# Attention edge-type penalties split between the Scalar and Vector engines, with the penalty's sign moved into the bf16 matmul operand

A Trainium2 kernel in raw Bass, reviewed for correctness before it was run.

## The reference

~~~python
import numpy as np
import jax
import jax.numpy as jnp
def _softmax(x, axis=-1):
    return jax.nn.softmax(x, axis=axis)
def _gelu(x):
    return jax.nn.gelu(x, approximate=True)
def _silu(x):
    return jax.nn.silu(x)
def _sigmoid(x):
    return jax.nn.sigmoid(x)
def _layernorm(x, axis=-1, eps=1e-05):
    m = jnp.mean(x, axis=axis, keepdims=True)
    v = jnp.var(x, axis=axis, keepdims=True)
    return (x - m) / jnp.sqrt(v + eps)
def _scatter_add(tgt, idx, src, axis=0):
    return tgt.at[idx].add(src)
def _segment_sum(src, seg, n):
    return jax.ops.segment_sum(src, seg, n)
kernel_name = 'mk_adj_ffn_d1_adj_r2_1a37ab'
def setup_inputs(seed: int=0):
    np.random.seed(seed)
    _w = jnp.asarray
    def _rec_inputs():
        import jax
        import jax.numpy as jnp
        _gk = jax.random.key(seed)
        x = -0.0002422 + 1 * jax.random.normal(jax.random.fold_in(_gk, 1), (128, 128, 128), jnp.float32)
        _a = jax.random.bernoulli(jax.random.fold_in(_gk, 2), 0.125, (128, 128, 128))
        _a = jnp.logical_or(_a, jnp.swapaxes(_a, -1, -2))
        _a = jnp.logical_or(_a, jnp.eye(128, dtype=bool))
        adj = _a.astype(jnp.int32)
        return (x, adj)
    x, adj = _rec_inputs()
    def _L0_gnn_setup():
        import jax, jax.numpy as jnp
        import numpy as np
        NEG_INF = -9000000000000000.0
        LEAKY_SLOPE = 0.2
        key = jax.random.key(seed)
        k1, k2, k3, k4, k5, k6 = jax.random.split(key, 6)
        B, N, D = (256, 200, 128)
        hidden = jax.random.normal(k1, (B, N, D), dtype=jnp.float32)
        adj = jax.random.randint(k2, (B, N, N), 0, 5, dtype=jnp.int32)
        a0 = jax.random.normal(k3, (D,), dtype=jnp.float32)
        a1 = jax.random.normal(k4, (D,), dtype=jnp.float32)
        a2 = jax.random.normal(k5, (D,), dtype=jnp.float32)
        a3 = jax.random.normal(k6, (D,), dtype=jnp.float32)
        return {'hidden': hidden, 'adj': adj, 'a0': a0, 'a1': a1, 'a2': a2, 'a3': a3}
    _L0_gnn_all = _L0_gnn_setup()
    _L0_gnn_in = {k: v for k, v in _L0_gnn_all.items() if k in ('a0', 'a1', 'a2', 'a3')}
    del _L0_gnn_all
    def _L0_ffn_setup():
        import jax, jax.numpy as jnp
        import numpy as np
        D_MODEL = 128
        N_EXPERTS = 16
        HIDDEN = 256
        SCALE = 0.02
        key = jax.random.key(seed)
        ks = jax.random.split(key, 5)
        x = jax.random.normal(ks[0], (4, 4096, D_MODEL), dtype=jnp.float32)
        gate_w = jax.random.normal(ks[1], (D_MODEL, N_EXPERTS), dtype=jnp.float32) * SCALE
        gate_b = jnp.zeros((N_EXPERTS,), dtype=jnp.float32)
        w1 = jax.random.normal(ks[2], (N_EXPERTS, D_MODEL, HIDDEN), dtype=jnp.float32) * SCALE
        w2 = jax.random.normal(ks[3], (N_EXPERTS, D_MODEL, HIDDEN), dtype=jnp.float32) * SCALE
        w3 = jax.random.normal(ks[4], (N_EXPERTS, HIDDEN, D_MODEL), dtype=jnp.float32) * SCALE
        return {'x': x, 'gate_w': gate_w, 'gate_b': gate_b, 'w1': w1, 'w2': w2, 'w3': w3}
    _L0_ffn_all = _L0_ffn_setup()
    _L0_ffn_in = {k: v for k, v in _L0_ffn_all.items() if k in ('gate_w', 'gate_b', 'w1', 'w2', 'w3')}
    del _L0_ffn_all
    return {'x': x, 'adj': adj, 'L0_gnn_a0': _L0_gnn_in['a0'], 'L0_gnn_a1': _L0_gnn_in['a1'], 'L0_gnn_a2': _L0_gnn_in['a2'], 'L0_gnn_a3': _L0_gnn_in['a3'], 'L0_ffn_gate_w': _L0_ffn_in['gate_w'], 'L0_ffn_gate_b': _L0_ffn_in['gate_b'], 'L0_ffn_w1': _L0_ffn_in['w1'], 'L0_ffn_w2': _L0_ffn_in['w2'], 'L0_ffn_w3': _L0_ffn_in['w3']}
def reference(x, adj, L0_gnn_a0, L0_gnn_a1, L0_gnn_a2, L0_gnn_a3, L0_ffn_gate_w, L0_ffn_gate_b, L0_ffn_w1, L0_ffn_w2, L0_ffn_w3):
    import jax
    import jax.numpy as jnp
    def _L0_gnn_ref(hidden, adj, a0, a1, a2, a3):
        import jax, jax.numpy as jnp
        import numpy as np
        NEG_INF = -9000000000000000.0
        LEAKY_SLOPE = 0.2
        def edge_score(a):
            s = jnp.einsum('bid,bjd->bij', hidden * a, hidden)
            return jax.nn.leaky_relu(s, LEAKY_SLOPE)
        e0, e1, e2, e3 = (edge_score(a0), edge_score(a1), edge_score(a2), edge_score(a3))
        alpha = jnp.where(adj == 1, e0, NEG_INF)
        alpha = jnp.where(adj == 2, e1, alpha)
        alpha = jnp.where(adj == 3, e2, alpha)
        alpha = jnp.where(adj == 4, e3, alpha)
        alpha = jax.nn.softmax(alpha, axis=-1)
        return jnp.matmul(alpha, hidden)
    def _L0_ffn_ref(x, gate_w, gate_b, w1, w2, w3):
        import jax, jax.numpy as jnp
        import numpy as np
        D_MODEL = 128
        N_EXPERTS = 16
        HIDDEN = 256
        SCALE = 0.02
        n_experts = w1.shape[0]
        logits = jnp.einsum('bsd,de->bse', x, gate_w) + gate_b
        probs = jax.nn.softmax(logits, axis=-1)
        top_probs, top_idx = jax.lax.top_k(probs, 2)
        top_probs = top_probs / jnp.sum(top_probs, axis=-1, keepdims=True)
        dispatch = jnp.sum(jax.nn.one_hot(top_idx, n_experts, dtype=x.dtype) * top_probs[..., None], axis=-2)
        h1 = jnp.einsum('bsd,edh->bseh', x, w1)
        h2 = jnp.einsum('bsd,edh->bseh', x, w2)
        hidden = jax.nn.silu(h1) * h2
        expert_out = jnp.einsum('bseh,eho->bseo', hidden, w3)
        return jnp.einsum('bseo,bse->bso', expert_out, dispatch)
    x = x + _L0_gnn_ref(_layernorm(x, axis=-1), adj, L0_gnn_a0, L0_gnn_a1, L0_gnn_a2, L0_gnn_a3)
    x = x + _L0_ffn_ref(_layernorm(x, axis=-1), L0_ffn_gate_w, L0_ffn_gate_b, L0_ffn_w1, L0_ffn_w2, L0_ffn_w3)
    return x
_drawn_inputs = setup_inputs
def setup_inputs(seed=0):
    import zlib
    import numpy as np
    out = dict(_drawn_inputs(seed))
    spreads = {'L0_ffn_gate_b': (0.0, 0.8)}
    factors = {'L0_ffn_gate_w': 8.0, 'L0_ffn_w1': 8.0, 'L0_ffn_w2': 8.0, 'L0_ffn_w3': 8.0}
    for name, (base, spread) in spreads.items():
        noise = np.random.default_rng([zlib.crc32(name.encode()), seed]).standard_normal(out[name].shape)
        drawn = base * np.exp(spread * noise) if base else spread * noise
        out[name] = jnp.asarray(drawn.astype(out[name].dtype))
    for name, factor in factors.items():
        out[name] = (out[name] * factor).astype(out[name].dtype)
    return out
~~~

## The kernel before

This version passed the check below.

Parts that the change does not touch are left out, as marked.

~~~python
import concourse.bass as bass
from concourse import mybir
from contextlib import ExitStack
import math
def gnn_then_moe(nc: bass.Bass, x, adj, a0, a1, a2, a3, gate_w, gate_b, w1, w2, w3, out):
    f32, bf16, i32, u32, u16 = (mybir.dt.float32, mybir.dt.bfloat16, mybir.dt.int32, mybir.dt.uint32,
                                mybir.dt.uint16)
    ALU, ACT, AX = mybir.AluOpType, mybir.ActivationFunctionType, mybir.AxisListType.X
    ds = bass.ds
    P = 128
    B, N, D = x.shape
    E, _, H = w1.shape
    K = 4
    T = 4
    G = B // T
    C = T * D
    TOP = 2
    EPS = 1e-5
    SLOPE = 0.2
    NEG_INF = -9e15
    TOKENS = B * N
    HC = H // P
    ROW = D + 6
    ROW2 = ROW + D
    RSTD, SHIFT, G0, SLOT1, G1, DEST = range(D, ROW)
    GATE = [G0, G1]
    W2 = 2 * P
    EW = 2 * H + HC * D
    UNIT = 1024
    AREA = 18 * UNIT
    IDLE = AREA - 3 * W2
    ROWS = E // 2 * AREA
    UP = 2 * H
    S = 12
    SURE = (TOKENS - E * (W2 - 1)) // W2
    PAIRS = TOKENS // W2 - SURE
    TILES = SURE + E // 2 + PAIRS
    TURNS_EACH = TILES // S
    BITS = 18
    MARK = 1 << BITS
    NOWHERE = 1 << 26
    EARLY = G - 6
    EARLY_TURNS = (EARLY * T * P - E * (W2 - 1)) // W2 // S
    LAST = 5
    FREE = 3
    LISTS = 12
    PADS = LISTS + 5
# ... lines 48 to 54 left out
    TILE = wholes[:first] + spread(mixed[:-LAST], spread(lones, wholes[first:])) + mixed[-LAST:]
    COPIES = [sum({"whole": 1, "lone": 0, "mixed": 2}[TILE[i][0]] for i in range(j % S, j + 1, S))
              for j in range(TILES)]
    HB, SB, XQ = 4, 6, 6
    T2 = 2 * T
    first_list = nc.dram_tensor("first_list", (ROWS, ROW), f32, kind="Internal").ap()
    second_list = nc.dram_tensor("second_list", (ROWS, ROW2), f32, kind="Internal").ap()
    x_v = x.rearrange("b n d -> n b d")
    adj_v = adj.rearrange("b n m -> n b m")
    table_row = nc.dram_tensor("table_row", (P, TOP), i32, kind="Internal").ap()
    out_rows = out.rearrange("b n d -> (b n) d")
    ctx = ExitStack()
    with ctx:
        def sb(name, shape, dt=f32):
            return ctx.enter_context(nc.sbuf_tensor(name, shape, dt))
        def pb(name, shape, dt=f32):
            return ctx.enter_context(nc.psum_tensor(name, shape, dt))
        def sem(name):
            return ctx.enter_context(nc.semaphore(name))
        X = sb("X", [P, XQ, C])
        wts = sb("wts", [P, E * EW])
        ident = sb("ident", [P, P])
        late = sb("late", [P, S * 2 * UP])
        attn = late[:, FREE * 2 * UP:]
        hTa = attn[:, (2 * K + 6) * C:(3 * K + 6) * C].rearrange("p (k c) -> p k c", k=K), \
            attn[:, 0:K * C].rearrange("p (k c) -> p k c", k=K)
        score = attn[:, K * C:(K + 1) * C]
        prob = attn[:, (K + 1) * C:(K + 3) * C].rearrange("p (q c) -> p q c", q=2)
        adjt = attn[:, (K + 3) * C:(K + 5) * C].bitcast(i32).rearrange("p (q c) -> p q c", q=2)
        adjb = attn[:, (K + 5) * C:(K + 6) * C].bitcast(bf16)[:, 0:C]
        pen = attn[:, (K + 6) * C:(2 * K + 6) * C].bitcast(bf16).rearrange("p (q k c) -> p q k c", q=2, k=K)
        identb = sb("identb", [P, P], bf16)
        stats = sb("stats", [P, 2, 2, T, 3])
        veps = sb("veps", [P, 2, 2, T])
        norm = sb("norm", [P, 2, 2, T, 2])
        euler = sb("euler", [P, T2])
        minus_half = sb("minus_half", [P, 2, T])
        negmean = sb("negmean", [P, 2, T])
        h = sb("h", [P, HB, C])
        hT = sb("hT", [P, 2, C])
        acol = sb("acol", [P, K])
        probT = sb("probT", [P, C])
        negmax = sb("negmax", [P, 2, T])
        unused = sb("unused", [P, T])
        rowsum = sb("rowsum", [P, 2, T])
        rinv = sb("rinv", [P, 2, T])
        stage = sb("stage", [P, SB, T * ROW])
        x1T = sb("x1T", [P, C])
        mean = sb("mean", [P, P])
        gwc = sb("gwc", [P, E])
        scaled = sb("scaled", [P, T, E])
        gwt = sb("gwt", [P, E])
# ... lines 107 to 180 left out
        TURNS = 4
# ... lines 182 to 186 left out
        bank = [pb(f"bank{i}", [P, 512]) for i in range(4)]
        psS = pb("psS", [P, T, K * D])
        psT, psE, psO, psL = bank
        psG = [psS[:, 0, :], psS[:, 1, :]]
        psU = [psS[:, 2, :], psS[:, 3, :]]
        psX = [psT[:, 0:W2], psT[:, W2:2 * W2]]
        psY = [psO[:, 0:W2], psO[:, W2:2 * W2]]
        s_const = sem("s_const")
        s_const2 = sem("s_const2")
        s_base = sem("s_base")
        s_small = sem("s_small")
        s_x = [sem(f"s_xg{i}") for i in range(XQ)]
        s_adj = [sem(f"s_adj{i}") for i in range(2)]
        s_turn2 = sem("s_turn2")
        s_turn = sem("s_turn")
        s_w = sem("s_w")
        s_st1 = sem("s_st1")
        s_ve = sem("s_ve")
        s_rs = sem("s_rs")
        s_sh = sem("s_sh")
        s_neg = sem("s_neg")
        s_h = sem("s_h")
        s_hTp = sem("s_hTp")
        s_hT = sem("s_hT")
        s_hTa = sem("s_hTa")
        s_S = sem("s_S")
        s_adjb = sem("s_adjb")
        s_pen = sem("s_pen")
        s_sel = sem("s_sel")
        s_nm = sem("s_nm")
        s_leaky = sem("s_leaky")
        s_prob = sem("s_prob")
        s_probTp = sem("s_probTp")
        s_probT = sem("s_probT")
        s_O = sem("s_O")
        s_rinv = sem("s_rinv")
        s_x1 = sem("s_x1")
        s_st2 = sem("s_st2")
        s_x1Tp = sem("s_x1Tp")
        s_x1T = sem("s_x1T")
        s_wmean = sem("s_wmean")
        s_gwc = sem("s_gwc")
        s_scaled = sem("s_scaled")
        s_L = sem("s_L")
# ... lines 231 to 260 left out
        s_lone = sem("s_lone")
        s_par = sem("s_par")
        s_padded = [sem(f"s_padded{r}") for r in range(TOP)]
        s_in = [sem(f"s_in{i}") for i in range(S)]
        s_we = [sem(f"s_we{i}") for i in range(S)]
        s_xn = [sem(f"s_xn{i}") for i in range(TURNS)]
        s_xTp = [sem(f"s_xTp{i}") for i in range(TURNS)]
        s_xT = [sem(f"s_xT{i}") for i in range(TURNS)]
        s_G = [sem(f"s_G{i}") for i in range(TURNS)]
        s_U = [sem(f"s_U{i}") for i in range(TURNS)]
        s_silu = [sem(f"s_silu{i}") for i in range(TURNS)]
        s_hid = [sem(f"s_hid{i}") for i in range(TURNS)]
        s_Y = [sem(f"s_Y{i}") for i in range(TURNS)]
        s_y = [sem(f"s_y{i}") for i in range(TURNS)]
        s_z = [sem(f"s_z{i}") for i in range(S)]
        CONSTS = 11
        AT = 2 * T * E
        def stage_v(p):
            return stage[:, p, :].rearrange("p (t c) -> p t c", t=T)
        def stage_pair(j):
            return stage[:, ds(2 * j % SB, 2), :].rearrange("p a (t c) -> p (a t) c", t=T)
        def wait(eng, s, value):
            if not isinstance(value, int) or value > 0:
                eng.wait_ge(s, value)
        def wait_apart(eng, *waits):
            waits = [(s, v if isinstance(v, int) else eng.snap(v)) for s, v in waits]
            eng.wait_ge(s_const, CONSTS)
            for s, value in waits:
                wait(eng, s, value)
        LAST_LAG = 1
        def steps(body):
            for s in range(-1, G + LAST_LAG):
                body(s, lambda lag: 0 <= s - lag < G)
        def pair(s, lag):
            return (s - lag) // 2 if 0 < s - lag < G and (s - lag) % 2 else None
        def norms(s):
            return slice(0 if s + 1 < G else 1, 2 if 0 <= s - 4 < G else 1)
        def tiles(eng, body, ahead, r, turns=1, between=None):
            first, end = r * TILES, (r + 1) * TILES
            def fixed(j):
# ... lines 301 to 308 left out
                    body(n, u, lambda d: True)
            for j in range(last * S, end + 1):
                fixed(j)
        def wait_in(eng, n, u, d):
            wait(eng, s_in[(u + d) % S], (n + (u + d) // S + 1) * 32)
        def done(eng, sems, n, u, d):
            wait(eng, sems[(u + d) % TURNS], n * (S // TURNS) + (u + d) // TURNS + 1)
        block = ctx.enter_context(nc.Block())
        @block.sync
        def _(sp):
            def load_x(g):
                wait(sp, s_x1, g - XQ + 1)
                sp.dma_start(X[:, g % XQ, :].rearrange("p (t d) -> p t d", t=T),
                             x_v[:, ds(g * T, T), :]).then_inc(s_x[g % XQ], 16)
            def load_adj(g):
                wait(sp, s_adjb, g - 1)
                sp.dma_start(adjt[:, g % 2, :].rearrange("p (t d) -> p t d", t=T),
                             adj_v[:, ds(g * T, T), :]).then_inc(s_adj[g % 2], 16)
            def load_expert(e):
                sp.dma_start(wts[:, ds(e * EW, H)], w1[ds(e, 1), :, :].rearrange("e d h -> d (e h)")
                             ).then_inc(s_w, 16)
                sp.dma_start(wts[:, ds(e * EW + H, H)], w2[ds(e, 1), :, :].rearrange("e d h -> d (e h)")
                             ).then_inc(s_w, 16)
                sp.dma_start(wts[:, ds(e * EW + 2 * H, HC * D)].rearrange("p (c o) -> p c o", c=HC),
                             w3[ds(e, 1), :, :].rearrange("e (c p) o -> p (e c) o", p=P)).then_inc(s_w, 16)
            load_x(0)
            load_adj(0)
            load_x(1)
            for k, a in enumerate((a0, a1, a2, a3)):
                sp.dma_start(acol[:, k:k + 1], a.rearrange("(d o) -> d o", o=1)).then_inc(s_small, 16)
            sp.dma_start(gwt[:, :], gate_w).then_inc(s_small, 16)
# ... lines 340 to 366 left out
            LISTS = ((first_list, ROW), (second_list, ROW2))
# ... lines 368 to 421 left out
                sp.sem_inc(s_turn, 1)
            for j in range(S):
                load_tile(1, j)
            load_whole_turns(1, whole_word)
            sp.wait_ge(s_padded[1], (E + 1) * 16)
            for j in range(EARLY_TURNS * S, TILES):
                load_tile(1, j)
            for u in range(S):
                sp.wait_ge(s_z[u], 2 * TURNS_EACH * 32)
        @block.gpsimd
        def _(pool):
            nc.gpsimd.memset(ident[:, :], 0.0).then_inc(s_const2, 1)
            nc.gpsimd.memset(ones[:, :], 1.0).then_inc(s_const2, 1)
            nc.gpsimd.memset(minus_half[:, :, :], -0.5).then_inc(s_const, 1)
            nc.gpsimd.memset(before[:, :], 0.0).then_inc(s_const, 1)
            nc.gpsimd.memset(euler[:, :], math.e).then_inc(s_const, 1)
            nc.gpsimd.memset(zeroE[:, :], 0.0).then_inc(s_const, 1)
            nc.gpsimd.memset(padding[:, :, :], 0.0).then_inc(s_const2, 1)
            nc.gpsimd.iota(eiota[:, :], [[1, E]], base=0, channel_multiplier=0,
                           allow_small_or_imprecise_dtypes=True).then_inc(s_const, 1)
            nc.gpsimd.iota(tileno[:, :], [[0, 1]], base=0, channel_multiplier=1,
                           allow_small_or_imprecise_dtypes=True).then_inc(s_const, 1)
            nc.gpsimd.iota(entry[:, :], [[1, 3 * E]], base=0, channel_multiplier=0,
                           allow_small_or_imprecise_dtypes=True).then_inc(s_const2, 1)
            nc.gpsimd.iota(nine[:, :], [[9, E]], base=0, channel_multiplier=0,
                           allow_small_or_imprecise_dtypes=True).then_inc(s_const2, 1)
            nc.gpsimd.iota(odd[:, :], [[0, E // 2], [1, 2]], base=0, channel_multiplier=0,
                           allow_small_or_imprecise_dtypes=True).then_inc(s_const2, 1)
            nc.gpsimd.iota(dest[:, :], [[N, B]], base=0, channel_multiplier=1).then_inc(s_const, 1)
            nc.gpsimd.iota(parity_i[:, :], [[0, 1]], base=0, channel_multiplier=1).then_inc(s_par, 1)
            nc.gpsimd.memset(unit[:, :], 0.0).then_inc(s_const2, 1)
            pool.wait_ge(s_const2, 7)
            nc.gpsimd.memset(unit[0:1, :], float(UNIT)).then_inc(s_const, 1)
            nc.gpsimd.affine_select(out=ident[:, :], in_=ident[:, :], compare_op=ALU.not_equal, fill=1.0,
                                    base=0, pattern=[[-1, P]], channel_multiplier=1).then_inc(s_const, 1)
            nc.gpsimd.affine_select(out=lower[:, :], in_=ones[:, :], compare_op=ALU.is_gt, fill=0.0,
                                    base=0, pattern=[[1, P]], channel_multiplier=-1).then_inc(s_const, 1)
            nc.gpsimd.memset(padding[:, :, SLOT1:SLOT1 + 1].bitcast(i32), NOWHERE).then_inc(s_pad, 1)
            nc.gpsimd.memset(padding[:, :, DEST:DEST + 1].bitcast(i32), NOWHERE).then_inc(s_pad, 1)
            nc.gpsimd.memset(takensum[:, :], 0.0).then_inc(s_const, 1)
            def places_and_norms(g):
                wait(pool, s_scat[g % SB], g // SB * (T * 16))
                pool.wait_ge(s_sh, g + 6)
                nc.gpsimd.tensor_copy(stage_v(g % SB)[:, :, DEST].bitcast(i32), dest[:, ds(g * T, T)]
                                      ).then_inc(s_dest, 1)
                nc.gpsimd.tensor_copy(stage_v(g % SB)[:, :, RSTD:SHIFT + 1], norm[:, g % 2, 1, :, :]
                                      ).then_inc(s_dest, 1)
            def norms_of(s):
                ln, b = norms(s), s % 2
                wait(pool, s_st1, min(s + 2, G))
                wait(pool, s_st2, s - 3)
                nc.gpsimd.tensor_scalar(veps[:, b, ln, :], stats[:, b, ln, :, 2], 1.0 / D, EPS, ALU.mult, ALU.add
                                        ).then_inc(s_ve, 1)
                wait(pool, s_sh, s + 1)
                nc.gpsimd.tensor_scalar(negmean[:, ln, :], stats[:, b, ln, :, 1], -1.0, None, ALU.mult
                                        ).then_inc(s_neg, 1)
                pool.wait_ge(s_ve, s + 2)
                wait(pool, s_h, min(s, G))
                wait(pool, s_scaled, s - 5)
                wait(pool, s_dest, 2 * (s - 6) + 2)
                nc.gpsimd.tensor_tensor(norm[:, b, ln, :, 0], veps[:, b, ln, :], minus_half[:, ln, :],
                                        ALU.pow).then_inc(s_rs, 1)
                pool.wait_ge(s_rs, s + 2)
                pool.wait_ge(s_neg, s + 2)
                nc.gpsimd.tensor_tensor(norm[:, b, ln, :, 1], negmean[:, ln, :], norm[:, b, ln, :, 0], ALU.mult
                                        ).then_inc(s_sh, 1)
            def second_gate(j):
                grp = stage_pair(j)
                pool.wait_ge(s_g1, j + 1)
                nc.gpsimd.tensor_tensor(grp[:, :, G1], e2[:, j % 2, :], grp[:, :, G0], ALU.mult).then_inc(s_g2, 1)
            def send(g):
                pool.wait_ge(s_dest, 2 * g + 2)
                pool.wait_ge(s_slot, g // 2 + 1)
                pool.wait_ge(s_g2, g // 2 + 1)
                for t in range(T):
                    pool.indirect_dma_start(
                        first_list[:, :], bass.IndirectOffsetOnAxis(ap=slot[:, g % SB, t:t + 1], axis=0),
                        stage_v(g % SB)[:, t, :], None).then_inc(s_scat[g % SB], 16)
            def step(s, on):
                if on(5):
# ... lines 502 to 507 left out
            def ratio(j):
                pool.wait_ge(s_gap, j + 1)
                wait(pool, s_g2, j - 1)
                nc.gpsimd.tensor_tensor(e2[:, j % 2, :], euler[:, :], gap[:, j % 2, :], ALU.pow).then_inc(s_e2p, 1)
            steps(step)
            places_and_norms(G - 4)
# ... lines 514 to 536 left out
            def first_out(n, u, on):
                if on(-1):
# ... lines 539 to 541 left out
                    for k in range(2):
                        pool.indirect_dma_start(
                            second_list[:, :],
                            bass.IndirectOffsetOnAxis(ap=xin[:, u, k, SLOT1:SLOT1 + 1].bitcast(i32), axis=0),
                            xin[:, u, k, :], None, bounds_check=ROWS - 1, oob_is_err=False
                        ).then_inc(s_z[u], 16)
            def second_out(n, u, on):
                if on(-1):
# ... lines 550 to 552 left out
                    for k in range(2):
                        pool.indirect_dma_start(
                            out_rows[:, :],
                            bass.IndirectOffsetOnAxis(ap=xin[:, u, k, DEST:DEST + 1].bitcast(i32), axis=0),
                            xin[:, u, k, 0:D], None, bounds_check=TOKENS - 1, oob_is_err=False
                        ).then_inc(s_z[u], 16)
            tiles(pool, first_out, 0, 0, 1, last_groups)
# ... lines 560 to 563 left out
        def _(act):
            act.wait_ge(s_const, CONSTS)
            nc.scalar.activation(unused[:, :], minus_half[:, 0, :], ACT.Exp)
            def ratio(j):
# ... lines 568 to 570 left out
            def weights(g):
# ... lines 572 to 574 left out
                for t in range(T):
                    c = slice(t * D, (t + 1) * D)
                    last = nc.scalar.activation(prob[:, p, c], prob[:, p, c], ACT.Exp, bias=negmax[:, p, t:t + 1],
                                                accum_out=rowsum[:, p, t:t + 1])
                last.then_inc(s_prob, 1)
            def turned_weights(g):
                act.wait_ge(s_probTp, g + 1)
                wait(act, s_O, g)
                nc.scalar.activation(probT[:, :], psO[:, :], ACT.Copy).then_inc(s_probT, 1)
            def turned_rows(g):
                act.wait_ge(s_x1Tp, g + 1)
                wait(act, s_L, g)
                nc.scalar.activation(x1T[:, :], psE[:, :], ACT.Copy).then_inc(s_x1T, 1)
            def step(s, on):
                b = s % 2
                if on(0):
                    act.wait_ge(s_adj[s % 2], (s // 2 + 1) * 16)
                    wait(act, s_pen, s)
                    nc.scalar.activation(adjb, adjt[:, s % 2, :], ACT.Copy).then_inc(s_adjb, 1)
                if pair(s, 6) is not None:
                    ratio(pair(s, 6))
                if s == 0:
                    act.wait_ge(s_small, 6 * 16)
                if on(0):
                    act.wait_ge(s_hTp, s + 1)
                    wait(act, s_S, s - 1)
                    nc.scalar.activation(hT[:, s % 2, :], psT[:, :], ACT.Copy)
                    for k in range(K):
                        last = nc.scalar.activation(hTa[s % 2][:, k, :], psT[:, :], ACT.Copy, scale=acol[:, k:k + 1])
                    last.then_inc(s_hT, 1)
                if on(2):
                    weights(s - 2)
                if on(-1):
                    g = s + 1
                    act.wait_ge(s_sh, s + 2)
                    wait(act, s_O, g - HB + 1)
                    for t in range(T):
                        last = nc.scalar.activation(h[:, g % HB, t * D:(t + 1) * D], X[:, g % XQ, t * D:(t + 1) * D],
                                                    ACT.Identity, scale=norm[:, b, 0, t, 0:1],
                                                    bias=norm[:, b, 0, t, 1:2])
                    last.then_inc(s_h, 1)
                if on(2):
# ... lines 617 to 621 left out
            def tile(r, n, u, on):
# ... lines 623 to 632 left out
                if on(2) and r == 0:
                    k = (u + 2) % S
                    wait_in(act, n, u, 2)
                    for t in range(2):
                        last = nc.scalar.activation(xin[:, k, t, ROW:ROW2], xin[:, k, t, 0:D], ACT.Identity,
                                                    scale=xin[:, k, t, RSTD:RSTD + 1], bias=xin[:, k, t, SHIFT:SHIFT + 1])
                    last.then_inc(s_xn[k % TURNS], 1)
            def pad(r, rows, width, e):
# ... lines 641 to 670 left out
        def _(dve):
            v = nc.vector
            def constants():
                dve.wait_ge(s_const, CONSTS)
                for r in range(TOP):
                    v.tensor_scalar(sign[:, r, 0, :], odd[:, :], -2.0, 1.0, ALU.mult, ALU.add).then_inc(s_base, 1)
                v.scalar_tensor_tensor(up[:, :], odd[:, :], float(AREA // UNIT // 2 - 1), nine[:, :], ALU.mult, ALU.add
                                       ).then_inc(s_base, 1)
                dve.wait_ge(s_base, 3)
                for r in range(TOP):
                    v.tensor_tensor(base[:, r * E:(r + 1) * E], up[:, :], sign[:, r, 0, :], ALU.mult
                                    ).then_inc(s_base, 1)
                v.tensor_scalar(upr[:, :], up[:, :], float(UNIT), None, ALU.mult).then_inc(s_base, 1)
                dve.wait_ge(s_base, 6)
                for r in range(TOP):
                    v.scalar_tensor_tensor(fstart[:, r, :], odd[:, :], -float(P), upr[:, :], ALU.mult, ALU.add
                                           ).then_inc(s_base, 1)
                    v.tensor_copy(base[32:33, r * E:(r + 1) * E], odd[32:33, :])
                v.tensor_copy(unit[32:33, :], ones[32:33, :])
                for a in (1, 2):
                    v.tensor_copy(sign[:, :, a, :], sign[:, :, 0, :])
                v.tensor_copy(early[:, 1, :], zeroE[:, 0:E])
                v.tensor_copy(skip[:, 0, :], zeroE[:, :])
                v.tensor_copy(skip[:, 1, :], zeroE[:, :])
                v.tensor_scalar(mean[:, :], ident[:, :], 0.0, 1.0 / D, ALU.mult, ALU.add)
                v.tensor_copy(identb[:, :], ident[:, :]).then_inc(s_base, 1)
            def places():
                dve.wait_ge(s_par, 1)
                dve.wait_ge(s_base, 9)
                link(v.tensor_scalar(parity_i[:, :], parity_i[:, :], 1, W2.bit_length() - 1, ALU.bitwise_and,
                                     ALU.logical_shift_left))
                v.tensor_scalar(swap[:, :], parity_i[:, :], -float(W2), None, ALU.add)
                link(v.scalar_tensor_tensor(nine[:, :], eiota[:, :], float(MARK), upr[:, :], ALU.mult, ALU.add))
                for r in range(TOP):
                    for a in (0, 1):
                        v.scalar_tensor_tensor(place[:, r, a, :], odd[:, :], swap[:, 0:1], nine[:, :], ALU.mult, ALU.add)
                    last = v.scalar_tensor_tensor(place[:, r, 2, :], odd[:, :], -float(P), nine[:, :], ALU.mult, ALU.add)
                link(last)
            links = [0]
            def link(ins):
                links[0] += 1
# ... lines 712 to 715 left out
            def early_list():
# ... lines 717 to 724 left out
                link(v.tensor_tensor_scan(eupto[:, :], early[:, 0, :], zeroE[:, 0:E], 0.0, ALU.add, ALU.add))
                v.tensor_scalar(epast[:, :], eupto[:, :], tileno[:, 0:1], None, ALU.is_le)
                link(v.tensor_tensor(ebehind[:, :], eupto[:, :], early[:, 0, :], ALU.subtract))
                v.tensor_reduce(ewhich[:, :], epast[:, :], AX, ALU.add)
                link(v.tensor_scalar(ewithin[:, :], ebehind[:, :], -1.0, tileno[:, 0:1], ALU.mult, ALU.add))
                v.tensor_tensor(emine[:, :], entry[:, 0:E], ewhich[:, 0:1].to_broadcast([P, E]), ALU.is_equal)
                link(v.scalar_tensor_tensor(estep[:, :], ewithin[:, :], float(P), sign[:, 0, 0, :], ALU.mult, ALU.mult))
                link(v.tensor_tensor(eword[:, :], estep[:, :], place[:, 0, 0, :], ALU.add))
                link(v.tensor_tensor(emyword[:, :], emine[:, :], eword[:, :], ALU.mult))
                v.tensor_reduce(etable[:, :], emyword[:, :], AX, ALU.add).then_inc(s_etab, 1)
            def select(g):
                dve.wait_ge(s_S, g + 1)
                wait(dve, s_leaky, g)
                v.tensor_reduce(score.rearrange("p (t d) -> p t d", t=T),
                                psS[:, :, :].rearrange("p t (k d) -> p t d k", k=K), AX, ALU.max
                                ).then_inc(s_sel, 1)
            def inverse_sums(g):
# ... lines 742 to 750 left out
            def leaky(g):
                dve.wait_ge(s_sel, g + 1)
                wait(dve, s_probTp, g - 1)
                v.scalar_tensor_tensor(prob[:, g % 2, :], score, SLOPE, score, ALU.mult, ALU.max
                                       ).then_inc(s_leaky, 1)
            def scale(g):
                dve.wait_ge(s_L, g + 1)
                dve.wait_ge(s_sh, g + 6)
# ... lines 759 to 770 left out
            def route(j):
# ... lines 772 to 774 left out
                else:
                    dve.wait_ge(s_e2p, j + 1 - (G // 2 - 2))
                v.tensor_scalar(den[:, :], e2[:, q, :], 1.0, None, ALU.add).then_inc(s_den, 1)
                dve.wait_ge(s_cum, j + 1)
                dve.wait_ge(s_L, min(2 * j + 3, G))
# ... lines 780 to 790 left out
                                    apply_absolute_value=True)
                    v.tensor_reduce(slot[:, ds(2 * j % SB, 2), :].rearrange("p a t -> p (a t)"),
                                    hit[:, :, 0:E], AX, ALU.add, apply_absolute_value=True).then_inc(s_slot, 1)
            def new_rows(g):
                dve.wait_ge(s_O, g + 1)
                dve.wait_ge(s_rinv, g + 1)
                wait(dve, s_scat[g % SB], g // SB * (T * 16))
                for t in range(T):
                    last = v.scalar_tensor_tensor(stage_v(g % SB)[:, t, 0:D], psO[:, t * D:(t + 1) * D],
                                                  rinv[:, g % 2, t:t + 1], X[:, g % XQ, t * D:(t + 1) * D],
                                                  ALU.mult, ALU.add)
                last.then_inc(s_x1, 1)
            def penalties(g):
                dve.wait_ge(s_adjb, g + 1)
                wait(dve, s_S, g - 1)
                for k in range(K):
                    last = v.tensor_scalar(pen[:, g % 2, k, :], adjb, float(k + 1), NEG_INF / SLOPE,
                                           ALU.not_equal, ALU.mult)
                last.then_inc(s_pen, 1)
            def second_stats(g):
                dve.wait_ge(s_x1, g + 1)
                wait(dve, s_sh, g + 4)
                for t in range(0, T, 2):
                    last = two_stats(g % 2, 1, t, stage_v(g % SB)[:, t:t + 2, 0:D].rearrange("p t d -> p d t"))
                last.then_inc(s_st2, 1)
            def top(g):
                h0 = g % 2
                dve.wait_ge(s_logit, g + 1)
                wait(dve, s_oh, g // 2)
                for t in range(T):
                    last = v.max(best[:, h0 * T + t, :], logit[:, t, :])
                last.then_inc(s_best, 1)
# ... lines 823 to 842 left out
            def step(s, on):
# ... lines 844 to 853 left out
                if on(5):
                    scale(s - 5)
                if on(2):
                    negative_max(s - 2)
# ... lines 858 to 860 left out
                if on(5):
                    logits(s - 5)
                if pair(s, 6) is not None:
                    route(pair(s, 6))
                if on(3) and s < G:
# ... lines 866 to 929 left out
            def lists(j):
# ... lines 931 to 963 left out
                if j == 3:
                    v.tensor_scalar(real_i[:, :], left_f[:, :], float((TURNS_EACH - 1) * 32), None, ALU.add
                                    ).then_inc(s_real, 1)
                    v.tensor_scalar(idle[:, :], which[:, :], 3.0 * E - 0.5, None, ALU.is_gt)
                    v.tensor_tensor(mine[:, :, :], entry[:, :].unsqueeze(1).to_broadcast(every),
                                    which[:, :].unsqueeze(2).to_broadcast(every), ALU.is_equal)
                    link(v.tensor_tensor(within2[:, :, :], within[:, :, :], skip[:, :, :], ALU.add))
                if j == 4:
                    link(v.scalar_tensor_tensor(within3[:, :, :], within2[:, :, :], float(P),
                                                sign[:, :, :, :].rearrange("p r a e -> p r (a e)"), ALU.mult, ALU.mult))
                    link(v.tensor_tensor(within4[:, :, :], within3[:, :, :],
# ... lines 975 to 978 left out
                if j == 6:
                    v.scalar_tensor_tensor(table[:, :], idle[:, :], float(IDLE), word[:, :], ALU.mult, ALU.add
                                           ).then_inc(s_tab, 1)
            def tile(r, n, u, on):
# ... lines 983 to 999 left out
        def _(pe):
            mm = nc.tensor.matmul
            pe.wait_ge(s_const, CONSTS)
            def step(s, on):
                def turn_rows():
                    pe.wait_ge(s_h, s + 1)
                    wait(pe, s_hT, s)
                    for t in range(T):
                        last = nc.tensor.transpose(psT[:, t * D:(t + 1) * D], h[:, s % HB, t * D:(t + 1) * D],
                                                   ident[:, :])
                    last.then_inc(s_hTp, 1)
                if on(0) and s != 1:
                    turn_rows()
                if s == 0:
                    pe.wait_ge(s_small, 6 * 16)
                    pe.wait_ge(s_base, 9)
                    mm(psL[:, 0:E], mean[:, :], gwt[:, :], start=True, stop=True).then_inc(s_wmean, 1)
                if on(1):
                    g = s - 1
                    pe.wait_ge(s_hT, g + 1)
                    wait(pe, s_sel, g)
                    for t in range(T):
                        if s == 1 and t == T // 2:
                            turn_rows()
                        mm(psS[:, t, :], hT[:, g % 2, t * D:(t + 1) * D], hTa[g % 2][:, :, t * D:(t + 1) * D],
                           start=True, stop=False)
                    pe.wait_ge(s_pen, g + 1)
                    for t in range(T):
                        last = mm(psS[:, t, :], identb[:, :], pen[:, g % 2, :, t * D:(t + 1) * D],
                                  start=False, stop=True)
                    last.then_inc(s_S, 1)
                if s == G:
                    pe.wait_ge(s_etab, 1)
                    mm(psT[0:1, P:2 * P], etable[:, 0:1], ident[:, :], start=True, stop=True).then_inc(s_etabT, 1)
                if on(2):
                    turn_weights(s - 2)
                if on(4):
                    turn_new_rows(s - 4)
                if on(2):
                    weighted_sums(s - 2)
                if pair(s, 5) is not None and s < G:
                    places_taken(pair(s, 5))
                if on(4):
                    gates(s - 4)
            def turn_weights(g):
                pe.wait_ge(s_prob, g + 1)
                wait(pe, s_x1, g)
                for t in range(T):
                    last = nc.tensor.transpose(psO[:, t * D:(t + 1) * D], prob[:, g % 2, t * D:(t + 1) * D],
                                               ident[:, :])
                last.then_inc(s_probTp, 1)
            def turn_new_rows(g):
                pe.wait_ge(s_x1, g + 1)
                wait(pe, s_x1T, g)
                for t in range(T):
                    last = nc.tensor.transpose(psE[:, t * D:(t + 1) * D], stage_v(g % SB)[:, t, 0:D], ident[:, :])
                last.then_inc(s_x1Tp, 1)
            def weighted_sums(g):
                pe.wait_ge(s_probT, g + 1)
                for t in range(T):
                    c = slice(t * D, (t + 1) * D)
                    last = mm(psO[:, c], probT[:, c], h[:, g % HB, c], start=True, stop=True)
                last.then_inc(s_O, 1)
            def places_taken(j):
# ... lines 1064 to 1066 left out
                LE = TOP * E
                at = psL[:, AT:AT + T2 * LE].rearrange("p (t e) -> p t e", e=LE)
                oh = onehot[:, j % 2, :, :]
                mm(at, unit[:, :], base[:, :].unsqueeze(1).to_broadcast([P, T2, LE]), start=True, stop=False)
                mm(at, lower[:, :], oh, start=False, stop=False)
                for t in range(T2 - 1):
                    n = T2 - 1 - t
                    mm(at[:, t + 1:, :], ones[:, :], oh[:, t:t + 1, :].to_broadcast([P, n, LE]),
                       start=False, stop=False)
                mm(at, ones[:, :], before[:, :].unsqueeze(1).to_broadcast([P, T2, LE]), start=False, stop=True
                   ).then_inc(s_cum, 1)
            def gates(g):
# ... lines 1079 to 1082 left out
                if g + 5 == EARLY + 6:
                    pe.wait_ge(s_before, EARLY // 2)
                    at = AT + T2 * TOP * E
                    mm(psL[:, at:at + E], ones[:, :], before[:, 0:E], start=True, stop=True).then_inc(s_ecount, 1)
                for t in range(T):
                    c = (g % 2 * T + t) * E
# ... lines 1089 to 1092 left out
            def last_groups(j):
# ... lines 1094 to 1111 left out
                if j == LISTS - 2:
                    pe.wait_ge(s_before, G // 2)
                    pe.wait_ge(s_hit, G // 2)
                    mm(psL[:, 0:TOP * E], ones[:, :], before[:, :], start=True, stop=True).then_inc(s_count, 1)
            def expert(word):
                return (word >> BITS) & (E - 1)
# ... lines 1118 to 1196 left out
_INS = ['x', 'adj', 'L0_gnn_a0', 'L0_gnn_a1', 'L0_gnn_a2', 'L0_gnn_a3', 'L0_ffn_gate_w', 'L0_ffn_gate_b',
        'L0_ffn_w1', 'L0_ffn_w2', 'L0_ffn_w3']
_OUTS = [((128, 128, 128), 'float32')]
def kernel(**inputs):
# ... lines 1201 to 1206 left out
    for name in _INS:
        a = _np.ascontiguousarray(inputs[name])
        arrays[f"in_{name}_dram"] = a
        args.append(nc.dram_tensor(f"in_{name}_dram", a.shape, _mybir.dt.from_np(a.dtype), kind="ExternalInput").ap())
    for i, (shape, dtype) in enumerate(_OUTS):
        dt = _mybir.dt.from_np(_np.dtype(dtype))
        args.append(nc.dram_tensor(f"out_{i}_dram", shape, dt, kind="ExternalOutput").ap())
# ... lines 1214 to 1218 left out
~~~

## The change

The four per-edge-type penalty planes were all built on the Vector engine by a compare and a multiply. The change moves the first plane to the Scalar engine, which computes `Square(ROOT*adj - ROOT*(k+1))` straight from the int32 adjacency tile: zero where the type matches and at least 2^56 elsewhere. The planes are now positive, and the matmul that adds them to the scores uses a negated bf16 identity, `minusb`. A new semaphore, `s_squares`, tells the Tensor engine that the plane is ready and the sync queue that the adjacency buffer is free.

~~~diff
--- before.py
+++ after.py
@@ -16,9 +16,10 @@
     C = T * D
     TOP = 2
     EPS = 1e-5
     SLOPE = 0.2
-    NEG_INF = -9e15
+    ROOT = 2.0 ** 28
+    SQUARES = 1
     TOKENS = B * N
     HC = H // P
     ROW = D + 6
     ROW2 = ROW + D
@@ -82,13 +83,14 @@
         prob = attn[:, (K + 1) * C:(K + 3) * C].rearrange("p (q c) -> p q c", q=2)
         adjt = attn[:, (K + 3) * C:(K + 5) * C].bitcast(i32).rearrange("p (q c) -> p q c", q=2)
         adjb = attn[:, (K + 5) * C:(K + 6) * C].bitcast(bf16)[:, 0:C]
         pen = attn[:, (K + 6) * C:(2 * K + 6) * C].bitcast(bf16).rearrange("p (q k c) -> p q k c", q=2, k=K)
-        identb = sb("identb", [P, P], bf16)
+        minusb = sb("minusb", [P, P], bf16)
         stats = sb("stats", [P, 2, 2, T, 3])
         veps = sb("veps", [P, 2, 2, T])
         norm = sb("norm", [P, 2, 2, T, 2])
         euler = sb("euler", [P, T2])
+        shift = sb("shift", [P, SQUARES])
         minus_half = sb("minus_half", [P, 2, T])
         negmean = sb("negmean", [P, 2, T])
         h = sb("h", [P, HB, C])
         hT = sb("hT", [P, 2, C])
@@ -211,8 +213,9 @@
         s_hTa = sem("s_hTa")
         s_S = sem("s_S")
         s_adjb = sem("s_adjb")
         s_pen = sem("s_pen")
+        s_squares = sem("s_squares")
         s_sel = sem("s_sel")
         s_nm = sem("s_nm")
         s_leaky = sem("s_leaky")
         s_prob = sem("s_prob")
@@ -272,9 +275,9 @@
         s_hid = [sem(f"s_hid{i}") for i in range(TURNS)]
         s_Y = [sem(f"s_Y{i}") for i in range(TURNS)]
         s_y = [sem(f"s_y{i}") for i in range(TURNS)]
         s_z = [sem(f"s_z{i}") for i in range(S)]
-        CONSTS = 11
+        CONSTS = 12
         AT = 2 * T * E
         def stage_v(p):
             return stage[:, p, :].rearrange("p (t c) -> p t c", t=T)
         def stage_pair(j):
@@ -320,9 +323,9 @@
                 wait(sp, s_x1, g - XQ + 1)
                 sp.dma_start(X[:, g % XQ, :].rearrange("p (t d) -> p t d", t=T),
                              x_v[:, ds(g * T, T), :]).then_inc(s_x[g % XQ], 16)
             def load_adj(g):
-                wait(sp, s_adjb, g - 1)
+                wait(sp, s_squares, g - 1)
                 sp.dma_start(adjt[:, g % 2, :].rearrange("p (t d) -> p t d", t=T),
                              adj_v[:, ds(g * T, T), :]).then_inc(s_adj[g % 2], 16)
             def load_expert(e):
                 sp.dma_start(wts[:, ds(e * EW, H)], w1[ds(e, 1), :, :].rearrange("e d h -> d (e h)")
@@ -433,8 +436,10 @@
             nc.gpsimd.memset(ident[:, :], 0.0).then_inc(s_const2, 1)
             nc.gpsimd.memset(ones[:, :], 1.0).then_inc(s_const2, 1)
             nc.gpsimd.memset(minus_half[:, :, :], -0.5).then_inc(s_const, 1)
             nc.gpsimd.memset(before[:, :], 0.0).then_inc(s_const, 1)
+            for k in range(SQUARES):
+                nc.gpsimd.memset(shift[:, k:k + 1], -ROOT * (k + 1)).then_inc(s_const, 1)
             nc.gpsimd.memset(euler[:, :], math.e).then_inc(s_const, 1)
             nc.gpsimd.memset(zeroE[:, :], 0.0).then_inc(s_const, 1)
             nc.gpsimd.memset(padding[:, :, :], 0.0).then_inc(s_const2, 1)
             nc.gpsimd.iota(eiota[:, :], [[1, E]], base=0, channel_multiplier=0,
@@ -590,8 +595,13 @@
                 if on(0):
                     act.wait_ge(s_adj[s % 2], (s // 2 + 1) * 16)
                     wait(act, s_pen, s)
                     nc.scalar.activation(adjb, adjt[:, s % 2, :], ACT.Copy).then_inc(s_adjb, 1)
+                    wait(act, s_S, s - 1)
+                    for k in range(SQUARES):
+                        last = nc.scalar.activation(pen[:, s % 2, k, :], adjt[:, s % 2, :], ACT.Square,
+                                                    scale=ROOT, bias=shift[:, k:k + 1])
+                    last.then_inc(s_squares, 1)
                 if pair(s, 6) is not None:
                     ratio(pair(s, 6))
                 if s == 0:
                     act.wait_ge(s_small, 6 * 16)
@@ -692,9 +702,9 @@
                 v.tensor_copy(early[:, 1, :], zeroE[:, 0:E])
                 v.tensor_copy(skip[:, 0, :], zeroE[:, :])
                 v.tensor_copy(skip[:, 1, :], zeroE[:, :])
                 v.tensor_scalar(mean[:, :], ident[:, :], 0.0, 1.0 / D, ALU.mult, ALU.add)
-                v.tensor_copy(identb[:, :], ident[:, :]).then_inc(s_base, 1)
+                v.tensor_scalar(minusb[:, :], ident[:, :], -1.0, None, ALU.mult).then_inc(s_base, 1)
             def places():
                 dve.wait_ge(s_par, 1)
                 dve.wait_ge(s_base, 9)
                 link(v.tensor_scalar(parity_i[:, :], parity_i[:, :], 1, W2.bit_length() - 1, ALU.bitwise_and,
@@ -802,10 +812,10 @@
                 last.then_inc(s_x1, 1)
             def penalties(g):
                 dve.wait_ge(s_adjb, g + 1)
                 wait(dve, s_S, g - 1)
-                for k in range(K):
-                    last = v.tensor_scalar(pen[:, g % 2, k, :], adjb, float(k + 1), NEG_INF / SLOPE,
+                for k in range(SQUARES, K):
+                    last = v.tensor_scalar(pen[:, g % 2, k, :], adjb, float(k + 1), ROOT * ROOT,
                                            ALU.not_equal, ALU.mult)
                 last.then_inc(s_pen, 1)
             def second_stats(g):
                 dve.wait_ge(s_x1, g + 1)
@@ -1023,10 +1033,11 @@
                             turn_rows()
                         mm(psS[:, t, :], hT[:, g % 2, t * D:(t + 1) * D], hTa[g % 2][:, :, t * D:(t + 1) * D],
                            start=True, stop=False)
                     pe.wait_ge(s_pen, g + 1)
+                    pe.wait_ge(s_squares, g + 1)
                     for t in range(T):
-                        last = mm(psS[:, t, :], identb[:, :], pen[:, g % 2, :, t * D:(t + 1) * D],
+                        last = mm(psS[:, t, :], minusb[:, :], pen[:, g % 2, :, t * D:(t + 1) * D],
                                   start=False, stop=True)
                     last.then_inc(s_S, 1)
                 if s == G:
                     pe.wait_ge(s_etab, 1)
~~~

## The check

The check is the build for the chip, then a run in the instruction-level simulator with its race detector on. The run must end, and the outputs must be finite and agree with the reference within bounds. The ways it can end:

A. it passes
B. a data race: two accesses to the same memory (SBUF, PSUM or DRAM) that nothing orders, a PSUM bank conflict among them
C. a semaphore race: a wait that different increments can meet, or an increment or clear that is not ordered with a wait and can change what the wait sees
D. deadlock or hang: instructions wait on each other for ever, whether the build finds the cycle, the simulator stops, or the run times out
E. NaN or inf turns up in an output or on the way
F. wrong values: finite, but they differ from the reference by more than the check allows
G. a read of memory that was never written or still holds another tile's data, or an access out of bounds
H. the build refuses the kernel: no space, an operand or instruction that the hardware rules do not allow, or a check of the builder such as low-precision accumulation
I. the chip stops the program with an error

## The review, before the run

**Constants.** `shift` is written by Pool and read by ACT as a bias. The `s_const` increments before the change are `minus_half`, `before`, `euler`, `zeroE`, `eiota`, `tileno`, `dest`, `unit[0:1]`, `ident`, `lower` and `takensum`, which makes 11. With `SQUARES = 1` there is one more, and `CONSTS = 12` matches. ACT waits for `CONSTS` before its first instruction. The last `s_base` increment moves from the `identb` copy to the `minusb` multiply, so the count of 9 holds.

**`pen`, write after read.** ACT writes plane 0 of half `s % 2` after `wait(act, s_S, s - 1)`. `s_S` rises once per group, so s-1 means group s-2 has been read, and that group was the half's last user. DVE keeps `wait(dve, s_S, g - 1)` for planes 1 to 3. The two engines write disjoint planes, and together they cover all four.

**`pen`, read after write.** PE waits for `s_pen >= g + 1` and `s_squares >= g + 1` before the penalty matmuls. Each rises once per group.

**`adjt`.** It now has two ACT readers, the `adjb` copy and then the square. `load_adj(g)` waits for `s_squares >= g - 1`, which is the square of group g-2. The copy precedes it on the same in-order engine. The kernel already relies on that pattern where `hT` is signalled by the last `hTa` write. Leaving `s_adjb` there would have raced.

**`late` reused by the expert phase.** `pen` and `adjt` lie inside `late`. Part of the reload code is not shown. Loads directed by the routing table depend on `s_etabT`, which PE raises at `s == G` after group G-1's score matmuls in program order. Those matmuls waited for `s_squares >= G`, so the last square precedes such reloads.

**Deadlock.** This is the place that deserves the least trust, because ACT now waits for `s_S` earlier in its step.
- ACT step s waits for group s-2, which PE runs early in its step s-1.
- That group needs `s_h >= s`, `s_hT >= s-1` and `s_squares >= s-1`, all from ACT step s-2. It also needs `s_pen >= s-1`, already implied by ACT's own `wait(act, s_pen, s)`, and `s_sel >= s-2` from an earlier DVE step.
- The same wait already stood before `hT`. Only `ratio(pair(s, 6))` now falls behind it, and that feeds DVE's `route` of step s, which group s-2 does not need.
- At the start, steps 0 and 1 skip the wait. Step 2 needs group 0, whose delayed `turn_rows` at PE step 1 needs `s_h >= 2` and `s_hT >= 1`, both from ACT step 0.
- `load_adj(4)` needs the square of step 2, hence group 0, whose inputs should be queued by then. The shown start of the queue order agrees, though the middle is left out.

**Numerics.** adj is 0 or 1.
- For adj = 1 the affine gives 2^28 - 2^28 = 0 exactly, so the square is 0 and the score is untouched.
- For adj = 0 it gives -2^28, whose square 2^56 is exact in bf16.
- Planes 1 to 3 give `ROOT * ROOT` = 2^56 in both cases.
- `minusb` holds -1 and -0.0, and the products with finite values are finite.
- Masked scores become about -7.2e16, or -1.4e16 after the leaky slope. The reference has -9e15; both vanish in the exponential, since the diagonal keeps one valid entry in every row. The sign is applied once.

**Operands and build.** ScalarE computes in fp32, and the Trainium skill's "ScalarE: Activation LUTs" page allows an immediate scale with a `[128,1]` bias. The int32 input was already accepted by the `Copy`; `Square` on it is new but ordinary. `shift` holds four bytes per partition, and one semaphore is added. A leftover use of `identb` or `NEG_INF` in unshown lines would stop the build, but none is visible.

**PSUM.** Banks, start and stop flags and operand shapes are unchanged.

Chances: A 93%, B 2%, C 0.5%, D 1.5%, E 0.5%, F 1%, G 0.3%, H 1%, I 0.2%.

Forecast: A

## The result

The version passed the check. It also gave the right result on a Trainium2 chip.

## An earlier try

An earlier version of this change deadlocked:

~~~text
DeadlockException: Deadlock detected!
simulate(): machine quiescent with 27 timeline(s) still parked — deadlock:
  core 0 I-10356: parked on SemWait { wait: SyncWait { sync_type: semaphore, id: 100, ant_name: Some("s_const"), wait_mode: sem_ge_imm, wait_value: Some(13), wait_reg: None }, receive_overhead_ns: 12 }
  core 0 I-3831: parked on SemWait { wait: SyncWait { sync_type: semaphore, id: 115, ant_name: Some("s_st1"), wait_mode: sem_ge_imm, wait_value: Some(2), wait_reg: None }, receive_overhead_ns: 35 }
  core 0 I-3833: parked on DeviceAcquire { device: Engine { engine: Pool, component: WAIT_STAGE }, role: OTHER, parts: DeviceParts { mask: 65535, mode: 0 } }
  core 0 I-3835: parked on DeviceAcquire { device: Engine { engine: Pool, component: WAIT_STAGE }, role: OTHER, parts: DeviceParts { mask: 65535, mode: 0 } }
  core 0 I-3837: parked on DeviceAcquire { device: Engine { engine: Pool, component: WAIT_STAGE }, role: OTHER, parts: DeviceParts { mask: 65535, mode: 0 } }
  core 0 I-5542: parked on SemWait { wait: SyncWait { sync_type: semaphore, id: 100, ant_name: Some("s_const"), wait_mode: sem_ge_imm, wait_value: Some(13), wait_reg: None }, receive_overhead_ns: 8 }
[cut]
~~~

From that version to this one:

~~~diff
--- before.py
+++ after.py
@@ -270,19 +270,19 @@
         s_xTp = [sem(f"s_xTp{i}") for i in range(TURNS)]
         s_xT = [sem(f"s_xT{i}") for i in range(TURNS)]
         s_G = [sem(f"s_G{i}") for i in range(TURNS)]
         s_U = [sem(f"s_U{i}") for i in range(TURNS)]
         s_silu = [sem(f"s_silu{i}") for i in range(TURNS)]
         s_hid = [sem(f"s_hid{i}") for i in range(TURNS)]
         s_Y = [sem(f"s_Y{i}") for i in range(TURNS)]
         s_y = [sem(f"s_y{i}") for i in range(TURNS)]
         s_z = [sem(f"s_z{i}") for i in range(S)]
-        CONSTS = 13
+        CONSTS = 12
         AT = 2 * T * E
         def stage_v(p):
             return stage[:, p, :].rearrange("p (t c) -> p t c", t=T)
         def stage_pair(j):
             return stage[:, ds(2 * j % SB, 2), :].rearrange("p a (t c) -> p (a t) c", t=T)
         def wait(eng, s, value):
             if not isinstance(value, int) or value > 0:
                 eng.wait_ge(s, value)
         def wait_apart(eng, *waits):
~~~

## Which parts matter

Each of these was run through the same check:

- the change without its part at lines 324 to 437 (from `wait(sp, s_adjb, g - 1)`) of the kernel before: deadlocked ("DeadlockException: Deadlock detected! / simulate(): machine quiescent with 27 timeline(s) still parked — deadlock: /   core 0 I-10355: parked on SemWait { wait: SyncWait { sync_type: semaphore, id: 100, ant_name: Some("s_const"), wait_mode: sem_ge_imm, wait_value: Some(12), wait_reg: None }, receive_overhead_ns: 12 }")

## Why

**The constant count.** The runs decide this one. In Pool's block, `s_const` is raised by `minus_half`, `before`, `shift`, `euler`, `zeroE`, `eiota`, `tileno`, `dest`, `unit[0:1]`, the two `affine_select` calls and `takensum`. With `SQUARES = 1` that is 12, and `CONSTS = 12`.

The earlier try kept the same 12 increments but had `CONSTS = 13`, and it deadlocked. Two of the printed instructions are parked on `s_const` at 13.

- **Waiters:** ACT and PE wait for `CONSTS` at the head of their blocks, and DVE waits in `constants()`. The log does not name the engines of the two parked instructions.
- **Increments:** in code order Pool's increments all stand before its step loop. Pool itself never waits for `s_const` in the printed start of its block.
- **Pool's own position:** an instruction is parked on `s_st1` at 2. If that is the shown `min(s + 2, G)`, it belongs to the step `s = 0`, after every constant.

So no cycle starts this hang: the count simply ends at 12. The only difference from that try to this version is the number.

The run without lines 324 to 437 shows the opposite slip. That part holds the `shift` memset, so 11 increments face a wait for 12, and the log shows an instruction parked on `s_const` with a wait value of 12.

**Reuse of `adjt`.** ACT now reads each adjacency tile twice, first in the `adjb` copy and then in the square. `wait(sp, s_squares, g - 1)` holds the load of group g until the square of group g-2 is done. That square follows the copy on the same engine. With `s_adjb` left there, the load could overwrite the tile while the square still reads it. This slip was not run alone: the part left out contains this line too, but that run stopped at `s_const`.

**Plane 0 of `pen`.** Before writing half `s % 2`, ACT runs `wait(act, s_S, s - 1)`, so PE has finished group s-2, the half's previous reader. The earlier `wait(act, s_pen, s)` would not be enough: through `penalties(s-1)` it only implies `s_S >= s - 2`. On the reading side, `pe.wait_ge(s_squares, g + 1)` precedes the penalty matmuls. `s_pen` now covers only planes 1 to 3, so that line is the wait that names plane 0. PE's earlier `pe.wait_ge(s_hT, g + 1)` is also met by an ACT instruction that follows the square of group g in code order, so whether leaving the line out would race is not settled (not run).

**No cycle through the new wait.** ACT's step s waits for group s-2, which PE multiplies in its step s-1. The `s_h`, `s_hT` and `s_squares` values needed there all come from ACT's step s-2 or earlier. The passing run covers the rest, including the lines left out.

**Numbers.**
- For adj = 1, plane 0 is `2^28 - 2^28 = 0`, so the score stays as it was.
- For adj = 0, plane 0 is 2^56, a power of two that bf16 holds exactly.
- Planes 1 to 3 are 2^56 for either value.
- `minusb` turns the planes negative once. Keeping the positive identity would have made the wrong types win the maximum (not run).
- 2^56 is finite, so its products with the zeros of `minusb` stay zero. An infinite penalty would give NaN there (not run).
- After the slope a masked score is about -1.4e16, against -9e15 in the reference. Both vanish in the softmax, since the diagonal keeps a valid entry in each row.

**Not settled.** No run isolates the `load_adj` wait, ACT's `s_S` wait or PE's `s_squares` wait. The inputs hold only 0 and 1, so types 2 to 4 were never exercised as matches.

## On a chip

A simulator pass leaves open whether the real ScalarE table gives exactly 0 and close enough to 2^56 for `Square`; the Trainium skill's "ScalarE: Activation LUTs" page gives one fused multiply-add before the lookup, per-function constants for ±0, and a budget of 1 ULP for square. The stated right result on a Trainium2 chip answers this for that run and its inputs.

## The review in hindsight

The review was right, and the step the runs bear out is "With `SQUARES = 1` there is one more, and `CONSTS = 12` matches." It listed the eleven existing increments by name and added the new one. That count separates this version from both failing runs, which stopped at `s_const` with 13 asked of 12 and 12 asked of 11.

It also gave the reason for moving the adjacency load to `s_squares`: "Leaving `s_adjb` there would have raced." No run isolates that claim, but the order of the two reads in ACT's step supports it.

It placed the least trust in ACT's earlier `s_S` wait and closed it by placing PE's step s-1 against ACT's step s-2. The passing run agrees. No real flaw shows in the reasoning.

## What to carry to other kernels

When a change adds or removes a setup instruction that raises a shared start-up semaphore, list every increment by name and compare the sum with the waited constant. Both failing runs here were one apart, and both deadlocked with an instruction parked on that wait. When a buffer gains a second reader, check that the wait that frees it covers every reader; here both readers are on one in-order engine, so the wait moved to the later one, and readers on different engines would each need to be covered. When one producer of a buffer becomes two, check that the consumer waits for both.
